# A change to a kernel

A Trainium2 kernel in raw Bass. Each change is traced through the code before it is run; then its result is given, and at the end why.

## The inputs

From the reference program:

~~~python
kernel_name = 'mk_conv_seq_d2_conv_nchw96_r2_7472c2'
~~~

The reference program's inputs, by name, type and shape:

~~~text
x: float32 [8, 48, 96, 96]
L0_conv_w_f: float32 [192, 96, 3, 3]
L0_conv_b_f: float32 [192]
L0_conv_w_b: float32 [192, 96, 3, 3]
L0_conv_b_b: float32 [192]
L0_conv_w_proj: float32 [48, 96]
L0_conv_gamma: float32 [48]
L0_conv_beta: float32 [48]
L1_conv_w_pw1: float32 [288, 48]
L1_conv_bn1_g: float32 [288]
L1_conv_bn1_b: float32 [288]
L1_conv_bn1_m: float32 [288]
L1_conv_bn1_v: float32 [288]
L1_conv_w_dw: float32 [288, 1, 3, 3]
L1_conv_bnd_g: float32 [288]
L1_conv_bnd_b: float32 [288]
L1_conv_bnd_m: float32 [288]
L1_conv_bnd_v: float32 [288]
L1_conv_w_pw2: float32 [48, 288]
L1_conv_bn2_g: float32 [48]
L1_conv_bn2_b: float32 [48]
L1_conv_bn2_m: float32 [48]
L1_conv_bn2_v: float32 [48]
L1_conv_w_mask: float32 [1, 48]
L1_conv_b_mask: float32 [1]
L1_conv_w_sal: float32 [288, 48]
L1_conv_b_sal: float32 [288]
~~~

## The kernel

This version passes the check below. Parts that the changes do not touch are left out, as marked.

~~~python
from contextlib import ExitStack
import numpy as np
import concourse.bass as bass
from concourse import mybir
F32 = mybir.dt.float32
F32R = mybir.dt.float32r
I32 = mybir.dt.int32
ACT = mybir.ActivationFunctionType
ALU = mybir.AluOpType
AX = mybir.AxisListType
B, C, H, W = 8, 48, 96, 96
HB = B // 2
HC = 48
HID = 288
P = 128
LO, HI = 0, 64
PX = H * W
NH = HB * W
WP = W + 2
HG = 96
NG = HID // HG
TOPK = 144
EPS = 1e-5
S1, T1, TAP, SD, TD, W2, NPAR = 0, 1, 2, 11, 12, 13, 64
UNITS = 3
UC = 64
PE_TAPS = [0, 1]
ACT_TAPS = [2, 3]
DVE_TAPS = [4, 5, 6, 7, 8]
CH = 8
CPX = CH * W
NCH = H // CH
AGAIN = 6
PKR = 2 * UNITS * P
PKF = UNITS * P + UNITS * len(PE_TAPS) * P + UNITS * 13 + 2
# ... lines 36 to 248 stand in the diff
    with ExitStack() as ctx:
        def sem(name):
            return ctx.enter_context(nc.semaphore(name))
        wp = ctx.enter_context(nc.sbuf_tensor("wp", [P, 64], F32))
        h_in = [ctx.enter_context(nc.sbuf_tensor(f"h_in{n}", [P, ROWS, B, W], F32)) for n in range(BUFS)]
        ps = ctx.enter_context(nc.psum_tensor("proj", [P, TURN, 512], F32))
        wp_loaded, gaps_zero = sem("wp_loaded"), sem("gaps_zero")
        h_loaded = [sem(f"h_loaded{n}") for n in range(BUFS)]
        row_summed, row_kept, row_measured = sem("row_summed"), sem("row_kept"), sem("row_measured")
        block = ctx.enter_context(nc.Block())
        @block.sync
        def _(sp):
            sp.dma_start(wp[:], w_proj).then_inc(wp_loaded, 16)
            sp.wait_ge(gaps_zero, BUFS)
            def body(i, first):
                for n in range(BUFS):
                    r = TURN * i + ROWS * n
                    at_least(sp, row_summed, r - TURN + ROWS)
                    for d in range(2):
                        sp.dma_start(h_in[n][64 * d:64 * d + HC],
                                     h_rows[bass.ds(r, ROWS), d].rearrange("r c b w -> c r b w")).then_inc(h_loaded[n], 16)
# ... lines 270 to 273 left out
        def _(pe):
            pe.wait_ge(wp_loaded, 16)
            def body(i, first):
                for k in range(TURN):
                    if k % ROWS == 0:
                        pe.wait_ge(h_loaded[k // ROWS], 32 * i + 32)
                    at_least(pe, row_kept, TURN * (i - 1) + k + 1)
                    for half in range(2):
                        mm = nc.tensor.matmul(ps[64 * half:64 * half + 64, k, 0:NH], wp[:],
                                              h_in[k // ROWS][:, k % ROWS, HB * half:HB * half + HB, :],
                                              start=True, stop=True)
                    mm.then_inc(row_summed, 1)
# ... lines 286 to 297 left out
        def _(dve):
            for n in range(BUFS):
                nc.vector.memset(h_in[n][:], 0.0).then_inc(gaps_zero, 1)
            with dve.Fori(0, H // TURN) as i:
                for k in range(TURN):
                    dve.wait_ge(row_kept, TURN * i + k + 1)
                    nc.vector.bn_stats(stats[:, bass.ds((TURN * i + k) * 6, 6)],
                                       y[:, :, bass.ds(TURN * i + k, 1), :]).then_inc(row_measured, 1)
            dve.wait_ge(row_measured, H)
def residual(nc, y, stats, consts, norms, x_lanes, x1_lanes, sums, folded):
    PART = 16 * W
    PARTS = HB * PX // PART
    BUFS = 4
    REPEATED = AGAIN * CPX // PART
    with ExitStack() as ctx:
        def sb(name, shape, dt=F32):
            return ctx.enter_context(nc.sbuf_tensor(name, shape, dt))
        def sem(name):
            return ctx.enter_context(nc.semaphore(name))
# ... lines 317 to 323 left out
        x_in = [sb(f"x_in{n}", [P, PART]) for n in range(BUFS)]
        part_sums = sb("part_sums", [P, PARTS])
        ps = ctx.enter_context(nc.psum_tensor("moment_ps", [P, 2], F32))
        pairing_loaded, nv_loaded, x_gaps = sem("pairing_loaded"), sem("nv_loaded"), sem("x_gaps")
        x_loaded = [sem(f"x2_loaded{n}") for n in range(BUFS)]
        x1_stored = [sem(f"x1_stored{n}") for n in range(BUFS)]
        step, averaged, rooted, relued, added = (sem(n) for n in ("step", "averaged", "rooted", "relued", "added"))
        block = ctx.enter_context(nc.Block())
        @block.sync
        def _(sp):
            sp.dma_start(pairing[:], consts[:, 0:P]).then_inc(pairing_loaded, 16)
            sp.dma_start(nv[:], norms).then_inc(nv_loaded, 16)
            sp.wait_ge(x_gaps, BUFS)
            def load(i, n):
                for half in range(2):
                    sp.dma_start(x_in[n][64 * half:64 * half + C],
                                 x_lanes[half, :, bass.ds((BUFS * i + n) * PART, PART)]).then_inc(x_loaded[n], 16)
# ... lines 341 to 347 left out
        def _(pool):
            def store(i, n, at):
                pool.wait_ge(added, BUFS * i + n + 1)
                pool.dma_start(x1_lanes[:, bass.ds(at * PART, PART)], x_in[n][:]).then_inc(x1_stored[n], 16)
# ... lines 352 to 361 left out
        def _(pe):
            pe.wait_ge(pairing_loaded, 16)
            pe.wait_ge(step, 3)
            nc.tensor.matmul(ps[:], pairing[:], moments[:], start=True, stop=True).then_inc(averaged, 1)
        @block.scalar
        def _(act):
            act.wait_ge(step, 6)
            nc.scalar.activation(root[:], tmp[:], ACT.Sqrt).then_inc(rooted, 1)
            act.wait_ge(step, 13)
            with act.Fori(0, PARTS // BUFS) as i:
                for n in range(BUFS):
                    at = y[:].rearrange("p b r w -> p (b r w)")[:, bass.ds((BUFS * i + n) * PART, PART)]
# ... lines 374 to 376 left out
        def _(dve):
            for n in range(BUFS):
                nc.vector.memset(x_in[n][:], 0.0).then_inc(x_gaps, 1)
            count = [0]
            def then(ins):
                count[0] += 1
                ins.then_inc(step, 1)
                dve.wait_ge(step, count[0])
# ... lines 385 to 393 left out
            nc.vector.tensor_scalar(ratio[:, 0:1], half_stat[:, 0:1], half_stat[:, 0:1], -1.0, ALU.mult,
                                    ALU.mult).then_inc(x_gaps, 1)
# ... lines 396 to 405 left out
            nc.vector.tensor_tensor(tmp[:], folded[:, 0, :], nv[:, 3, :], ALU.mult).then_inc(x_gaps, 1)
            dve.wait_ge(x_gaps, BUFS + 3)
            then(nc.vector.tensor_tensor(folded[:, 1, :], nv[:, 2, :], tmp[:], ALU.subtract))
            with dve.Fori(0, PARTS // BUFS) as i:
                for n in range(BUFS):
                    dve.wait_ge(relued, BUFS * i + n + 1)
                    dve.wait_ge(x_loaded[n], 32 * i + 32)
                    at = y[:].rearrange("p b r w -> p (b r w)")[:, bass.ds((BUFS * i + n) * PART, PART)]
# ... lines 414 to 417 left out
def selection(nc, consts, w_sal, b_sal, hid, w_pw1, sums, folded, packs_r, packs_f, passes):
    PASSES = 2
    NU = PASSES * UNITS
    with ExitStack() as ctx:
        def sb(name, shape, dt=F32):
            return ctx.enter_context(nc.sbuf_tensor(name, shape, dt))
        def sem(name):
            return ctx.enter_context(nc.semaphore(name))
        cst = sb("cst", [P, 3 * P + HG + NU * UC])
        ident, ones = cst[:, P:2 * P], cst[:, 2 * P:3 * P]
        before = cst[:, 3 * P:3 * P + HG]
# ... lines 429 to 434 left out
        spread = [sb(f"spread{n}", [HG, NG, HG]) for n in range(2)]
# ... lines 436 to 443 left out
        ps_s = ctx.enter_context(nc.psum_tensor("ps_s", [P, NG, B], F32))
        ps_b = [ctx.enter_context(nc.psum_tensor(f"ps_b{n}", [P, 512], F32)) for n in range(2)]
        ps_p = ctx.enter_context(nc.psum_tensor("ps_p", [P, NG, B], F32))
        ps_t = ctx.enter_context(nc.psum_tensor("ps_t", [P, B], F32))
        ps_w = ctx.enter_context(nc.psum_tensor("ps_w", [P, 512], F32))
        ps_q = ctx.enter_context(nc.psum_tensor("ps_q", [P, 512], F32))
        loaded, dve_did, pe_did, act_did = (sem(n) for n in ("s_loaded", "dve_did", "pe_did", "act_did"))
        stored = [sem(f"pk_stored{n}") for n in range(2)]
# ... lines 452 to 462 left out
        def _(dve):
# ... lines 464 to 500 left out
            for pair in range(HB):
# ... lines 502 to 507 left out
                for q in range(PASSES):
# ... lines 509 to 513 left out
                    for half in range(2):
                        lanes = slice(64 * half, 64 * half + 64)
                        src = ps_w[lanes, 0:NU * UC].rearrange("p (u r) -> p u r", u=NU)[:, UNITS * q:UNITS * q + UNITS, :]
# ... lines 517 to 522 left out
                    for half in range(2):
                        lanes = slice(64 * half, 64 * half + 64)
                        src = ps_w[lanes, 0:NU * UC].rearrange("p (u r) -> p u r", u=NU)[:, UNITS * q:UNITS * q + UNITS, :]
                        do(nc.vector.tensor_tensor(r[lanes, 1, :, lanes], src, r[lanes, 0, :, lanes], ALU.subtract), False)
                    for u in range(UNITS):
                        for k, tap in enumerate(PE_TAPS):
                            at = PK_DIAG + (u * len(PE_TAPS) + k) * P
                            col = PK_PAR + u * 13 + TAP + tap
# ... lines 531 to 544 left out
        def _(pe):
# ... lines 546 to 550 left out
            for g in range(NG):
                for half in range(2):
                    mm = nc.tensor.matmul(ps_s[0:HG, g, HB * half:HB * half + HB], ws[:, half, g, :], sums[:],
# ... lines 554 to 563 left out
            first = True
            for g in range(NG):
                for k in range(g + 1):
                    nc.tensor.matmul(ps_p[0:HG, g, :], (before if k == g else ones)[0:HG, 0:HG], chosen[:, k, :],
                                     start=first, stop=(g == NG - 1 and k == g), skip_group_check=True)
                    first = False
# ... lines 570 to 611 left out
def bottleneck(nc, w_mask, b_mask, x1_lanes, out_lanes, packs_r, packs_f, passes):
    AHEAD = 3
    NT = len(DVE_TAPS)
    with ExitStack() as ctx:
        def sb(name, shape, dt=F32):
            return ctx.enter_context(nc.sbuf_tensor(name, shape, dt))
        def sem(name):
            return ctx.enter_context(nc.semaphore(name))
# ... lines 620 to 634 left out
        zeros = sb("zeros", [P, UNITS, WP])
        z = sb("z", [P, CPX])
        zm = sb("zm", [P, CPX])
        ps1 = [ctx.enter_context(nc.psum_tensor(f"ps1_{n}", [P, 2, 512], F32)) for n in range(2)]
        psd = ctx.enter_context(nc.psum_tensor("psd", [P, 2, 512], F32))
        ps2 = ctx.enter_context(nc.psum_tensor("ps2", [P, 2, 512], F32))
# ... lines 641 to 683 left out
        def _(sp):
# ... lines 685 to 695 left out
            def one_pass(q):
                before = x1_lanes if q == 0 else out_lanes
                def cols(pair, k):
# ... lines 699 to 705 left out
                def store(pair, Ci, k, n):
                    sp.wait_ge(out_done, Ci + 1)
                    sp.dma_start(out_lanes[:, cols(pair, k)], outb[n][:]).then_inc(out_stored[n], 16)
# ... lines 709 to 736 left out
        def _(pe):
# ... lines 738 to 742 left out
            def pw1(Ci, n, pp, u):
# ... lines 744 to 754 left out
                for m in range(2):
                    for i, (w, v) in enumerate(((hi, xh[n]), (hi, xl[n]), (lo, xh[n]))):
                        mm = nc.tensor.matmul(ps1[u % 2][:, m, 0:NH], w, v[:, m * NH:(m + 1) * NH],
                                              start=(i == 0), stop=(i == 2))
                mm.then_inc(pw1_done, 1)
            def taps(Ci, slot, pp, j):
                if j == 0:
                    pe.wait_ge(above_done, Ci + 1)
                pe.wait_ge(psd_read, 3 * Ci + j)
                for m in range(2):
                    for i, tap in enumerate(PE_TAPS):
                        at = PK_DIAG + (j * len(PE_TAPS) + i) * P
                        mm = nc.tensor.matmul(psd[:, m, 0:NH], pk_f[pp][:, at:at + P], window(j, slot, tap)[:, m],
                                              start=(i == 0), stop=(i == len(PE_TAPS) - 1))
                mm.then_inc(taps_done, 1)
            def pw2(Ci, pp, j):
# ... lines 771 to 773 left out
                for m in range(2):
                    mm = nc.tensor.matmul(ps2[:, m, 0:NH], pk_f[pp][:, j * P:(j + 1) * P], h2[j][:, m * NH:(m + 1) * NH],
                                          start=(j == 0), stop=(j == UNITS - 1), skip_group_check=True)
                mm.then_inc(pw2_done, 1)
            def step(Pi, k, pack, slot, third):
# ... lines 779 to 802 left out
        def _(act):
# ... lines 804 to 809 left out
            def high(Ci, n, loads):
                act.wait_ge(x1_in[n], loads)
                act.wait_ge(pw1_done, 4 * Ci - 8)
                nc.scalar.activation(xh[n][:], x1[n][:], ACT.Copy).then_inc(xh_done, 1)
# ... lines 814 to 821 left out
            def prods(Ci, slot, pp, j):
# ... lines 823 to 825 left out
                for i, tap in enumerate(ACT_TAPS):
                    nc.scalar.activation(rows(prod[j][i][:]), window(j, slot, tap), ACT.Copy,
                                         scale=par(pp, j, TAP + tap)).then_inc(prod_done, 1)
# ... lines 829 to 838 left out
            def step(Pi, k, pack, slot, third):
# ... lines 840 to 867 left out
        def _(dve):
# ... lines 869 to 876 left out
            nc.vector.tensor_tensor(wm[1][:], wm_raw[:], wm[0][:], ALU.subtract).then_inc(wm_split, 1)
# ... lines 878 to 897 left out
            def masked(Ci, n):
                dve.wait_ge(z_done, Ci + 1)
                dve.wait_ge(out_done, Ci)
                nc.vector.tensor_tensor(zm[:], z[:], mask[n][:], ALU.mult).then_inc(zm_done, 1)
            def step(Pi, k, pack, slot, third):
# ... lines 903 to 920 left out
        def _(pool):
# ... lines 922 to 927 left out
            nc.gpsimd.memset(zeros[:], 0.0).then_inc(borders, 1)
            nc.gpsimd.memset(h1[:], 0.0).then_inc(borders, 1)
            pool.wait_ge(borders, 2)
            def low(Ci, n):
                pool.wait_ge(xh_done, Ci + 1)
                nc.gpsimd.tensor_tensor(xl[n][:], x1[n][:], xh[n][:], ALU.subtract).then_inc(xl_done, 1)
            def halo(Ci, n):
                prev = (n + 2) % 3
                pool.wait_ge(relu1_done, 3 * Ci + 3)
                last, first = h1[:, :, prev, CH, 1:1 + W], h1[:, :, n, 1, 1:1 + W]
                nc.gpsimd.tensor_tensor(h1[:, :, prev, CH + 1, 1:1 + W], first, zeros[:, :, 0:W], ALU.add).then_inc(below_done, 1)
                nc.gpsimd.tensor_tensor(h1[:, :, n, 0, 1:1 + W], last, zeros[:, :, 0:W], ALU.add).then_inc(above_done, 1)
            def edge(Ci, n):
                prev = (n + 2) % 3
                pool.wait_ge(relu1_done, 3 * Ci + 3)
                nc.gpsimd.tensor_tensor(h1[:, :, prev, CH + 1, :], zeros[:], zeros[:], ALU.add).then_inc(below_done, 1)
                nc.gpsimd.tensor_tensor(h1[:, :, n, 0, :], zeros[:], zeros[:], ALU.add).then_inc(above_done, 1)
            def add_pair(Ui, j):
                pool.wait_ge(prod_done, 2 * Ui + 2)
                nc.gpsimd.tensor_tensor(prod[j][0][:], prod[j][0][:], prod[j][1][:], ALU.add).then_inc(pair_sum, 1)
            def gather(Ui, j):
# ... lines 949 to 951 left out
                nc.gpsimd.tensor_tensor(full[j][:], acc[j][:], prod[j][0][:], ALU.add).then_inc(full_done, 1)
            def add_base(Ci, n, loads):
# ... lines 954 to 956 left out
                nc.gpsimd.tensor_tensor(outb[n][:], zm[:], base[n][:], ALU.add).then_inc(out_done, 1)
            def step(Pi, k, pack, slot, third):
                Ci, nxt = chunk0(Pi) + k, (slot + 2) % 3
                inside = not (isinstance(k, int) and k == 0)
                add_pair(3 * Ci, 0)
                if inside:
                    gather(3 * Ci - 1, 2)
                add_pair(3 * Ci + 1, 1)
                low(Ci + 3, slot)
                gather(3 * Ci, 0)
                add_pair(3 * Ci + 2, 2)
                if isinstance(k, int) and k == NCH - 2:
                    edge(Ci + 2, nxt)
                else:
                    halo(Ci + 2, nxt)
                gather(3 * Ci + 1, 1)
                if inside:
                    add_base(Ci - 1, nxt, nth(Pi, third if slot else third - 1))
            for k in range(3):
                low(AHEAD + k, k)
# ... lines 977 to 988 stand in the diff
        sums = sb("sums", [P, HB])
        folded = sb("folded", [P, 2, 8])
        passes = sb("passes", [1, 1], I32)
        with ExitStack() as own:
            y = own.enter_context(nc.sbuf_tensor("y", [P, HB, H, W], F32))
            stats = own.enter_context(nc.sbuf_tensor("stats", [P, 6 * H], F32))
            projection(nc, h_rows, w_proj, y, stats)
            residual(nc, y, stats, consts, norms, x_lanes, x1_lanes, sums, folded)
        selection(nc, consts, w_sal, b_sal, hid, w_pw1, sums, folded, packs_r, packs_f, passes)
        bottleneck(nc, w_mask, b_mask, x1_lanes, out, packs_r, packs_f, passes)
def kernel(x, L0_conv_w_f, L0_conv_b_f, L0_conv_w_b, L0_conv_b_b, L0_conv_w_proj, L0_conv_gamma, L0_conv_beta,
           L1_conv_w_pw1, L1_conv_bn1_g, L1_conv_bn1_b, L1_conv_bn1_m, L1_conv_bn1_v, L1_conv_w_dw,
           L1_conv_bnd_g, L1_conv_bnd_b, L1_conv_bnd_m, L1_conv_bnd_v, L1_conv_w_pw2,
           L1_conv_bn2_g, L1_conv_bn2_b, L1_conv_bn2_m, L1_conv_bn2_v, L1_conv_w_mask, L1_conv_b_mask,
           L1_conv_w_sal, L1_conv_b_sal):
    import concourse.bacc as bacc
    from concourse.bass_utils import run_bass_kernel_spmd
    def arr(a):
        return np.ascontiguousarray(a)
    def halves(a):
        out = np.zeros((P,) + a.shape[1:], np.float32)
# ... lines 1010 to 1027 stand in the diff
    norms = np.zeros((P, 4, 8), np.float32)
    for kind, (one, mid, two) in enumerate(((L1_conv_bn1_v, L1_conv_bnd_v, L1_conv_bn2_v),
                                            (L1_conv_bn1_g, L1_conv_bnd_g, L1_conv_bn2_g),
                                            (L1_conv_bn1_b, L1_conv_bnd_b, L1_conv_bn2_b),
                                            (L1_conv_bn1_m, L1_conv_bnd_m, L1_conv_bn2_m))):
        norms[0:HG, kind, 0:NG] = arr(one).reshape(NG, HG).T
        norms[0:HG, kind, NG:2 * NG] = arr(mid).reshape(NG, HG).T
        norms[:, kind, 6] = halves(arr(two))
    norms[:, 1, 7] = halves(arr(L0_conv_gamma))
    norms[:, 2, 7] = halves(arr(L0_conv_beta))
    units = 2 * UNITS
    consts = np.zeros((P, 3 * P + HG + units * UC), np.float32)
    for half in range(2):
        for other in range(2):
            consts[64 * half + np.arange(C), 64 * other + np.arange(C)] = 0.5
    consts[np.arange(P), P + np.arange(P)] = 1.0
    consts[:, 2 * P:3 * P] = 1.0
    consts[0:HG, 3 * P:3 * P + HG] = np.triu(np.ones((HG, HG), np.float32), 1)
    place = np.full((units, UC), -2.0, np.float32)
    place[:, :C] = np.arange(units * C).reshape(units, C)
    consts[:, 3 * P + HG:] = place.reshape(-1)
    w_sal = np.zeros((P, 2, NG, HG), np.float32)
    sal_t = arr(L1_conv_w_sal).T.reshape(C, NG, HG)
    w_sal[LO:LO + C, 0] = sal_t
    w_sal[HI:HI + C, 1] = sal_t
    b_sal = arr(arr(L1_conv_b_sal).reshape(NG, HG).T)
    hid = np.zeros((HG, NG, NPAR), np.float32)
    hid[:, :, TAP:TAP + 9] = arr(L1_conv_w_dw).reshape(NG, HG, 9).transpose(1, 0, 2)
    hid[:, :, W2:W2 + C] = arr(L1_conv_w_pw2).T.reshape(NG, HG, C).transpose(1, 0, 2)
    w_pw1 = np.zeros((HG, NG, 64), np.float32)
    w_pw1[:, :, :C] = arr(L1_conv_w_pw1).reshape(NG, HG, C).transpose(1, 0, 2)
    w_mask = np.zeros((P, P), np.float32)
    w_mask[LO:LO + C, LO:LO + C] = arr(L1_conv_w_mask).reshape(C, 1)
    w_mask[HI:HI + C, HI:HI + C] = arr(L1_conv_w_mask).reshape(C, 1)
    b_mask = np.zeros((P, 1), np.float32)
    b_mask[:] = arr(L1_conv_b_mask)
    x = arr(x)
# ... lines 1065 to 1071 stand in the diff
    args = [nc.dram_tensor(name, a.shape, mybir.dt.from_np(a.dtype), kind="ExternalInput").ap() for name, a in ins.items()]
    args.append(nc.dram_tensor("out", (P, HB * PX), F32, kind="ExternalOutput").ap())
    build(nc, *args)
    r = run_bass_kernel_spmd(nc, [ins], core_ids=[0])
    got = r.results[0]["out"].reshape(2, 64, HB, H, W)[:, :C]
    return np.ascontiguousarray(got.transpose(0, 2, 1, 3, 4).reshape(B, C, H, W))
~~~

## The check

Each version is built for the chip and then run in the instruction-level simulator with its race detector on. The run must end, and the outputs must be finite and agree with the reference within bounds. A version can fail by a data race, a semaphore race, a deadlock, NaN or inf, wrong values, a read of memory that it has not written, or a refusal by the build. The simulator fills memory that was never written with NaN and refuses most reads of bytes that still belong to an earlier tile. The race detector takes semaphore waits and drains, with what follows from them, as order. Queue order serves between TensorE's matmuls and transposes, except in the row-tile case below; on another engine it does not order a compute instruction's write after an earlier compute instruction's read, whatever the distance. It also counts as data races, when nothing orders them, two engines on one PSUM bank and 32-partition quadrant, reads included; two matmuls from different row tiles of one tiling mode into one bank and quadrant; and two Pool instructions in which different Q7 cores both read or both write the same 16 partitions, the cores being counted from each operand's start partition. A wait on an engine's compute instruction covers its earlier compute instructions. Most reads of SBUF or PSUM bytes last written under another tensor's name are refused, padding included.

## Change 1, to the kernel above

~~~diff
--- before.py
+++ after.py
@@ -36,213 +36,263 @@
 PK_DIAG = UNITS * P
 PK_PAR = PK_DIAG + UNITS * len(PE_TAPS) * P
 PK_S2 = PK_PAR + UNITS * 13
+KINDS = ((0, 1), (1, 4), (4, 7))
 def at_least(eng, sem, value):
     if not isinstance(value, int) or value > 0:
         eng.wait_ge(sem, value)
-def recurrence(nc, x_rows, w_gates, h_rows):
+def recurrence(nc, x_rows, w_gates, w_kinds, h_rows, x_split):
     STEPS = H
+    PASSES = 7
+    FULL = B * WP
+    AHEAD_X = 2
     with ExitStack() as ctx:
         def sb(name, shape, dt=F32):
             return ctx.enter_context(nc.sbuf_tensor(name, shape, dt))
         def sem(name):
             return ctx.enter_context(nc.semaphore(name))
-        w_raw = sb("w_raw", [P, 12, P])
-        w_hi = sb("w_hi", [P, 12, P], F32R)
-        w_lo = sb("w_lo", [P, 12, P], F32R)
-        top = [[sb(f"top{d}{e}", [P, B, WP], F32R) for e in range(2)] for d in range(2)]
-        rest = [[sb(f"rest{d}{e}", [P, B, WP], F32R) for e in range(2)] for d in range(2)]
-        x_raw = [[sb(f"x_raw{d}{e}", [P, B, W]) for e in range(2)] for d in range(2)]
-        sig_if = [sb(f"sig_if{g}", [P, HB, W]) for g in range(4)]
-        tanh_g = [sb(f"tanh_g{g}", [P, HB, W]) for g in range(4)]
-        sig_o = [sb(f"sig_o{g}", [P, HB, W]) for g in range(4)]
-        i_g = [sb(f"i_g{g}", [P, HB, W]) for g in range(4)]
-        f_c = [sb(f"f_c{g}", [P, HB, W]) for g in range(4)]
-        cell = [sb(f"cell{g}", [P, HB, W]) for g in range(4)]
-        tanh_c = [sb(f"tanh_c{g}", [P, HB, W]) for g in range(4)]
-        h_new = [[sb(f"h_new{g}{e}", [P, HB, W]) for e in range(2)] for g in range(4)]
-        gates = [ctx.enter_context(nc.psum_tensor(f"gates{k}", [P, 2, 512], F32)) for k in range(2)]
-        w_loaded, w_split = sem("w_loaded"), sem("w_split")
-        x_loaded = [[sem(f"x_loaded{d}{e}") for e in range(2)] for d in range(2)]
-        h_stored = [[sem(f"h_stored{g}{e}") for e in range(2)] for g in range(4)]
-        zeroed, cells_zero = sem("zeroed"), sem("cells_zero")
+        kinds = sb("kinds", [P, 2, 3])
+        w_raw = sb("w_raw", [P, PASSES, 4, P])
+        w_high = sb("w_high", [P, PASSES, 4, P], F32R)
+        w_part = sb("w_part", [P, PASSES, 4, P])
+        w_all = sb("w_all", [P, PASSES, 4, P], F32R)
+        spread = [[sb(f"spread{d}{e}", [P, B, WP], F32R) for e in range(2)] for d in range(2)]
+        single = [[sb(f"single{d}{e}", [P, B, WP], F32R) for e in range(2)] for d in range(2)]
+        double = [[sb(f"double{d}{e}", [P, B, WP], F32R) for e in range(2)] for d in range(2)]
+        x_raw = [sb(f"x_raw{e}", [P, B, W]) for e in range(2)]
+        x_parts = [sb(f"x_parts{e}", [P, 2, B, WP], F32R) for e in range(2)]
+        sig_i, sig_f, tanh_g, sig_o, i_g, f_c, cell, tanh_c = (
+            [sb(f"{n}{p}", [P, HB, W]) for p in range(2)]
+            for n in ("sig_i", "sig_f", "tanh_g", "sig_o", "i_g", "f_c", "cell", "tanh_c"))
+        h_new = [[sb(f"h_new{p}{e}", [P, HB, W]) for e in range(2)] for p in range(2)]
+        gates = [ctx.enter_context(nc.psum_tensor(f"gates{k}", [P, 2, 512], F32)) for k in range(4)]
+        w_loaded = [sem(f"w_loaded{n}") for n in range(3)]
+        kinds_loaded, w_high_ready, w_part_ready, w_ready = (
+            sem(n) for n in ("kinds_loaded", "w_high_ready", "w_part_ready", "w_ready"))
+        raw_in = [sem(f"raw_in{e}") for e in range(2)]
+        split_stored = [sem(f"split_stored{e}") for e in range(2)]
+        x_in = [[sem(f"x_in{d}{e}") for e in range(2)] for d in range(2)]
+        h_stored = [[sem(f"h_stored{p}{e}") for e in range(2)] for p in range(2)]
+        raw_clear, parts_clear, zeroed, gates_zero = (sem(n) for n in ("raw_clear", "parts_clear", "zeroed", "gates_zero"))
         x_high, x_low = sem("x_high"), sem("x_low")
-        if_summed, go_summed = sem("if_summed"), sem("go_summed")
-        sif_ready, tg_ready, so_ready, tc_ready = (sem(n) for n in ("sif_ready", "tg_ready", "so_ready", "tc_ready"))
-        ig_fc_ready = sem("ig_fc_ready")
-        cell_ready, h_ready, hi_ready, lo_ready = (sem(n) for n in ("cell_ready", "h_ready", "hi_ready", "lo_ready"))
-        def halves(g):
-            return slice(HB * (g // 2), HB * (g // 2) + HB)
+        if_summed, go_summed, if_ready, tg_ready, so_ready = (
+            sem(n) for n in ("if_summed", "go_summed", "if_ready", "tg_ready", "so_ready"))
+        single_ready, double_ready, lo_ready = (sem(n) for n in ("single_ready", "double_ready", "lo_ready"))
+        fc_ready, ig_ready, cell_ready, tc_ready, h_ready = (
+            sem(n) for n in ("fc_ready", "ig_ready", "cell_ready", "tc_ready", "h_ready"))
+        def halves(p):
+            return slice(HB * p, HB * p + HB)
+        def lanes(d):
+            return slice(HI * d, HI * d + HC)
         def row(d, t):
             return t if d == 0 else t * -1 + (H - 1)
+        BOTH = slice(0, HI + HC)
         block = ctx.enter_context(nc.Block())
+        MID = STEPS // 4
         def turns(eng, body):
-            body(0, True, False)
-            with eng.Fori(1, STEPS // 2 - 1) as i:
-                body(i, False, False)
-            body(STEPS // 2 - 1, False, True)
+            body(0, True, False, False)
+            with eng.Fori(1, MID - 1) as i:
+                body(i, True, False, False)
+            body(MID - 1, False, True, False)
+            with eng.Fori(MID, STEPS // 2 - 1) as i:
+                body(i, False, True, False)
+            body(STEPS // 2 - 1, False, True, True)
         @block.sync
         def _(sp):
-            sp.dma_start(w_raw[:], w_gates).then_inc(w_loaded, 16)
-            for t in range(2):
+            def load_raw(b, e):
                 for d in range(2):
-                    sp.dma_start(x_raw[d][t][HI:HI + C], x_rows[row(d, t)]).then_inc(x_loaded[d][t], 16)
-            def store(t, e, g):
-                sp.wait_ge(h_ready, 4 * t + g + 1)
-                sp.dma_start(h_rows[row(g % 2, t), g % 2, :, halves(g), :],
-                             h_new[g][e][0:HC]).then_inc(h_stored[g][e], 16)
-            def body(i, first, last):
+                    sp.dma_start(x_raw[e][lanes(d)], x_rows[row(d, b)]).then_inc(raw_in[e], 16)
+            def store_split(b, e):
+                sp.wait_ge(x_low, b + 1)
+                sp.dma_start(x_split[b], x_parts[e][BOTH].bitcast(F32).rearrange("p s b w -> p (s b w)")
+                             ).then_inc(split_stored[e], 16)
+            def load_x(t, e, later):
+                for d in range(2):
+                    at_least(sp, go_summed, 4 * t - 5 + d)
+                    rows_at = x_split[t * -1 + (H - 1)] if later else x_split[t]
+                    lane = HI * (1 - d if later else d)
+                    parts = rows_at.rearrange("p (s f) -> p s f", s=2)
+                    def taps(first, step, count):
+                        return bass.AP(tensor=rows_at.tensor, offset=rows_at.offset + (2 * lane + first) * FULL,
+                                       ap=[[1, 3], [step * FULL, count], [1, FULL - 2]])
+                    def flat(a):
+                        return a.bitcast(F32).rearrange("p b w -> p (b w)")
+                    for to, src in (
+                            (flat(spread[d][e][0:48])[:, 0:FULL - 2], taps(2 * 40, 1, 16)),
+                            (flat(spread[d][e][48:96])[:, 0:FULL - 2], taps(2 * 32, 2, 16)),
+                            (flat(single[d][e][48:128]), parts[lane:lane + 40].rearrange("p s f -> (p s) f")),
+                            (flat(double[d][e][48:64]), parts[lane:lane + 16, 0]),
+                            (flat(double[d][e][112:128]), parts[lane + 16:lane + 32, 0])):
+                        sp.dma_start(to, src).then_inc(x_in[d][e], 16)
+            def store_h(t, p, e):
+                sp.wait_ge(h_ready, 2 * t + p + 1)
+                for d in range(2):
+                    sp.dma_start(h_rows[row(d, t), d, :, halves(p), :], h_new[p][e][lanes(d)]).then_inc(h_stored[p][e], 16)
+            sp.wait_ge(raw_clear, 2)
+            load_raw(0, 0)
+            for n, (a, b) in enumerate(KINDS):
+                sp.dma_start(w_raw[:, a:b], w_gates[:, a:b]).then_inc(w_loaded[n], 16)
+                if n == 0:
+                    sp.dma_start(kinds[:], w_kinds).then_inc(kinds_loaded, 16)
+                    load_raw(1, 1)
+            store_split(0, 0)
+            load_raw(2, 0)
+            store_split(1, 1)
+            sp.wait_ge(zeroed, 8)
+            sp.wait_ge(split_stored[0], 16)
+            load_x(0, 0, False)
+            def body(i, splits, meets, last):
                 for e in range(2):
                     t = 2 * i + e
-                    if not last:
-                        for d in range(2):
-                            sp.wait_ge(x_low, 2 * t + d + 1)
-                            sp.dma_start(x_raw[d][e][HI:HI + C],
-                                         x_rows[row(d, t + 2)]).then_inc(x_loaded[d][e], 16)
-                    for g in range(4):
-                        store(t, e, g)
+                    if not (last and e == 1):
+                        later = meets and not (isinstance(i, int) and i == MID - 1 and e == 0)
+                        if not later:
+                            sp.wait_ge(split_stored[1 - e], 16 * (i + 1 + e))
+                        elif isinstance(i, int) and i == MID - 1:
+                            for n in range(2):
+                                sp.wait_ge(split_stored[n], 16 * MID)
+                        load_x(t + 1, 1 - e, later)
+                    if splits:
+                        store_split(t + 2, e)
+                        load_raw(t + 3, 1 - e)
+                    if not (isinstance(i, int) and i == 0 and e == 0):
+                        store_h(t - 1, 1, 1 - e)
+                    store_h(t, 0, e)
             turns(sp, body)
-            for g in range(4):
+            store_h(STEPS - 1, 1, 1)
+            for p in range(2):
                 for e in range(2):
-                    sp.wait_ge(h_stored[g][e], 16 * STEPS // 2)
+                    sp.wait_ge(h_stored[p][e], 32 * STEPS // 2)
+            for e in range(2):
+                sp.wait_ge(raw_in[e], 32 * (MID + 1 - e))
         @block.tensor
         def _(pe):
-            pe.wait_ge(w_split, 2)
-            pe.wait_ge(zeroed, 1)
-            def body(i, first, last):
+            pe.wait_ge(zeroed, 12)
+            def body(i, splits, meets, last):
                 for k in range(8):
-                    e, g = k // 4, k % 4
-                    d = g % 2
+                    e, p, d = k // 4, k % 4 // 2, k % 2
                     t, s = 2 * i + e, 8 * i + k
-                    pe.wait_ge(x_low, 2 * t + d + 1)
-                    at_least(pe, hi_ready, s - 3)
-                    at_least(pe, lo_ready, s - 3)
-                    at_least(pe, so_ready, s - 1)
+                    if p == 0:
+                        pe.wait_ge(x_in[d][e], 80 * (i + 1))
+                    at_least(pe, so_ready, s - 3)
                     for m in range(2):
-                        n = 0
-                        for tap in range(3):
-                            at = (d * 3 + tap) * 2 + m
-                            a = top[d][e][0:112, halves(g), tap:tap + W]
-                            b = rest[d][e][0:112, halves(g), tap:tap + W]
-                            for w, v in ((w_hi, a), (w_lo, a), (w_hi, b)):
-                                mm = nc.tensor.matmul(gates[k % 2][:, m, 0:NH], w[0:112, at, :], v,
-                                                      start=(n == 0), stop=(n == 8))
-                                n += 1
+                        for n in range(PASSES):
+                            if isinstance(i, int) and i == 0 and k == 0 and m == 0 and n in (0, 1, 4):
+                                pe.wait_ge(w_ready, 1 + (n + 2) // 3)
+                            if m == 0 and n == 1:
+                                at_least(pe, single_ready, s - 3)
+                            if m == 0 and n == 4:
+                                at_least(pe, double_ready, s - 3)
+                                at_least(pe, lo_ready, s - 3)
+                            moving, tap = ((spread, 0) if n == 0 else (single, n - 1) if n < 4 else (double, n - 4))
+                            mm = nc.tensor.matmul(gates[k % 4][:, m, 0:NH], w_all[:, n, 2 * d + m, :],
+                                                  moving[d][e][:, halves(p), tap:tap + W],
+                                                  start=(n == 0), stop=(n == PASSES - 1))
                         mm.then_inc(go_summed if m else if_summed, 1)
             turns(pe, body)
         @block.scalar
         def _(act):
-            def gates_in(s, k):
-                act.wait_ge(if_summed, s + 1)
-                nc.scalar.activation(sig_if[k % 4][:], gates[k % 2][:, 0, 0:NH], ACT.Sigmoid).then_inc(sif_ready, 1)
-            def gates_out(s, k):
-                act.wait_ge(go_summed, s + 1)
-                nc.scalar.activation(tanh_g[k % 4][0:HC], gates[k % 2][0:HC, 1, 0:NH], ACT.Tanh).then_inc(tg_ready, 1)
-                nc.scalar.activation(sig_o[k % 4][HI:HI + HC], gates[k % 2][HI:HI + HC, 1, 0:NH],
-                                     ACT.Sigmoid).then_inc(so_ready, 1)
-            def cell_out(s, k):
-                act.wait_ge(cell_ready, s + 1)
-                nc.scalar.activation(tanh_c[k % 4][HI:HI + HC], cell[k % 4][HI:HI + HC], ACT.Tanh).then_inc(tc_ready, 1)
-            def body(i, first, last):
+            for n, (a, b) in enumerate(KINDS):
+                act.wait_ge(w_loaded[n], 16)
+                nc.scalar.activation(w_high[:, a:b], w_raw[:, a:b], ACT.Copy).then_inc(w_high_ready, 1)
+            act.wait_ge(gates_zero, 1)
+            def body(i, splits, meets, last):
                 for k in range(8):
+                    p, d = k % 4 // 2, k % 2
                     s = 8 * i + k
-                    gates_in(s, k)
-                    if not (first and k == 0):
-                        cell_out(s - 1, k + 7)
-                    gates_out(s, k)
+                    g = gates[k % 4]
+                    act.wait_ge(if_summed, s + 1)
+                    nc.scalar.activation(sig_i[p][lanes(d)], g[0:HC, 0, 0:NH], ACT.Sigmoid)
+                    nc.scalar.activation(sig_f[p][lanes(d)], g[HI:HI + HC, 0, 0:NH], ACT.Sigmoid).then_inc(if_ready, 1)
+                    act.wait_ge(go_summed, s + 1)
+                    nc.scalar.activation(tanh_g[p][lanes(d)], g[0:HC, 1, 0:NH], ACT.Tanh).then_inc(tg_ready, 1)
+                    nc.scalar.activation(sig_o[p][lanes(d)], g[HI:HI + HC, 1, 0:NH], ACT.Sigmoid).then_inc(so_ready, 1)
+                    if d == 1:
+                        q = 4 * i + k // 2
+                        act.wait_ge(cell_ready, q + 1)
+                        nc.scalar.activation(tanh_c[p][BOTH], cell[p][BOTH], ACT.Tanh).then_inc(tc_ready, 1)
             turns(act, body)
-            cell_out(4 * STEPS - 1, 7)
         @block.vector
         def _(dve):
-            dve.wait_ge(w_loaded, 16)
-            nc.vector.tensor_copy(w_hi[:], w_raw[:]).then_inc(w_split, 1)
-            dve.wait_ge(w_split, 1)
-            nc.vector.tensor_tensor(w_lo[:], w_raw[:], w_hi[:], ALU.subtract).then_inc(w_split, 1)
-            for g in range(4):
-                clear = nc.vector.memset(cell[g][HI:HI + HC], 0.0)
-            clear.then_inc(cells_zero, 1)
-            dve.wait_ge(cells_zero, 1)
-            def new_cell(s, k, first):
-                g = k % 4
-                dve.wait_ge(sif_ready, s + 1)
-                at_least(dve, cell_ready, s - 3)
-                nc.vector.tensor_tensor(f_c[g][HI:HI + HC], sig_if[g][HI:HI + HC], cell[g][HI:HI + HC],
-                                        ALU.mult).then_inc(ig_fc_ready, 1)
-                dve.wait_ge(tg_ready, s + 1)
-                nc.vector.tensor_tensor(i_g[g][HI:HI + HC], sig_if[g][0:HC], tanh_g[g][0:HC],
-                                        ALU.mult).then_inc(ig_fc_ready, 1)
-                dve.wait_ge(ig_fc_ready, 2 * s + 2)
-                nc.vector.tensor_tensor(cell[g][HI:HI + HC], f_c[g][HI:HI + HC], i_g[g][HI:HI + HC],
-                                        ALU.add).then_inc(cell_ready, 1)
-            def new_h(s, k, stored):
-                g, e = k % 4, k // 4
-                dve.wait_ge(tc_ready, s + 1)
-                dve.wait_ge(so_ready, s + 1)
-                at_least(dve, h_stored[g][e], stored)
-                at_least(dve, lo_ready, s - 7)
-                nc.vector.tensor_tensor(h_new[g][e][0:HC], sig_o[g][HI:HI + HC], tanh_c[g][HI:HI + HC],
-                                        ALU.mult).then_inc(h_ready, 1)
-                dve.wait_ge(h_ready, s + 1)
-                nc.vector.tensor_copy(top[g % 2][1 - e][0:HC, halves(g), 1:1 + W],
-                                      h_new[g][e][0:HC]).then_inc(hi_ready, 1)
-            def high_x(t, e, d, loaded):
-                dve.wait_ge(x_loaded[d][e], loaded)
-                at_least(dve, go_summed, 4 * t - 5 + d)
-                nc.vector.tensor_copy(top[d][e][HI:HI + C, :, 1:1 + W], x_raw[d][e][HI:HI + C]).then_inc(x_high, 1)
-            dve.wait_ge(zeroed, 1)
+            for e in range(2):
+                nc.vector.memset(x_raw[e][32:64], 0.0).then_inc(raw_clear, 1)
+                nc.vector.memset(x_parts[e][:].bitcast(F32), 0.0).then_inc(parts_clear, 1)
             for d in range(2):
-                high_x(0, 0, d, 16)
-            def body(i, first, last):
-                for k in range(8):
-                    s, e = 8 * i + k, k // 4
-                    if k > 0:
-                        new_h(s - 1, k - 1, 16 * i)
-                    elif not first:
-                        new_h(s - 1, 7, 16 * (i - 1))
-                    new_cell(s, k, first)
-                    if k % 4 < 2 and not (last and e == 1):
-                        high_x(2 * i + e + 1, 1 - e, k % 4, 16 * (i + 1 + e))
+                nc.vector.memset(single[d][0][:].bitcast(F32), 0.0).then_inc(zeroed, 1)
+                nc.vector.memset(double[d][0][:].bitcast(F32), 0.0).then_inc(zeroed, 1)
+            dve.wait_ge(parts_clear, 2)
+            def high_x(b, e, loaded, stored):
+                dve.wait_ge(raw_in[e], loaded)
+                at_least(dve, split_stored[e], stored)
+                nc.vector.tensor_copy(x_parts[e][BOTH, 0, :, 1:1 + W], x_raw[e][BOTH]).then_inc(x_high, 1)
+            def low_x0(b, e):
+                dve.wait_ge(x_high, b + 1)
+                nc.vector.tensor_tensor(x_parts[e][BOTH, 1, :, 1:1 + W], x_raw[e][BOTH],
+                                        x_parts[e][BOTH, 0, :, 1:1 + W], ALU.subtract).then_inc(x_low, 1)
+            for b in range(AHEAD_X):
+                high_x(b, b, 32, 0)
+                low_x0(b, b)
+            for a in (sig_i, sig_f, tanh_g, sig_o, cell):
+                for p in range(2):
+                    clear = nc.vector.memset(a[p][:] if a is cell else a[p][32:64], 0.0)
+            clear.then_inc(gates_zero, 1)
+            dve.wait_ge(kinds_loaded, 16)
+            for n, (a, b) in enumerate(KINDS):
+                dve.wait_ge(w_high_ready, n + 1)
+                nc.vector.tensor_scalar(w_part[:, a:b], w_high[:, a:b].bitcast(F32), kinds[:, 1, n:n + 1], None,
+                                        ALU.mult).then_inc(w_part_ready, 1)
+                dve.wait_ge(w_part_ready, n + 1)
+                nc.vector.scalar_tensor_tensor(w_all[:, a:b], w_raw[:, a:b], kinds[:, 0, n:n + 1], w_part[:, a:b],
+                                               ALU.mult, ALU.add).then_inc(w_ready, 1)
+            dve.wait_ge(gates_zero, 1)
+            def body(i, splits, meets, last):
+                for k in range(0, 8, 2):
+                    e, p = k // 4, k % 4 // 2
+                    t, s, q = 2 * i + e, 8 * i + k, 4 * i + k // 2
+                    dve.wait_ge(if_ready, s + 2)
+                    at_least(dve, cell_ready, q - 1)
+                    nc.vector.tensor_tensor(f_c[p][BOTH], sig_f[p][BOTH], cell[p][BOTH], ALU.mult).then_inc(fc_ready, 1)
+                    dve.wait_ge(tg_ready, s + 2)
+                    nc.vector.tensor_tensor(i_g[p][BOTH], sig_i[p][BOTH], tanh_g[p][BOTH], ALU.mult).then_inc(ig_ready, 1)
+                    dve.wait_ge(fc_ready, q + 1)
+                    dve.wait_ge(ig_ready, q + 1)
+                    nc.vector.tensor_tensor(cell[p][BOTH], f_c[p][BOTH], i_g[p][BOTH], ALU.add).then_inc(cell_ready, 1)
+                    if p == 0 and splits:
+                        high_x(t + AHEAD_X, e, 32 * (i + 2), 16 * (i + 1))
+                    dve.wait_ge(tc_ready, q + 1)
+                    dve.wait_ge(so_ready, s + 2)
+                    at_least(dve, h_stored[p][e], 32 * i)
+                    at_least(dve, lo_ready, s - 6)
+                    nc.vector.tensor_tensor(h_new[p][e][BOTH], sig_o[p][BOTH], tanh_c[p][BOTH], ALU.mult).then_inc(h_ready, 1)
+                    dve.wait_ge(h_ready, q + 1)
+                    for d in range(2):
+                        nc.vector.tensor_copy(single[d][1 - e][0:HC, halves(p), 1:1 + W],
+                                              h_new[p][e][lanes(d)]).then_inc(single_ready, 1)
+                        nc.vector.tensor_copy(double[d][1 - e][lanes(d), halves(p), 1:1 + W],
+                                              h_new[p][e][lanes(d)]).then_inc(double_ready, 1)
+            dve.wait_ge(zeroed, 12)
             turns(dve, body)
-            new_h(4 * STEPS - 1, 7, 16 * (STEPS // 2 - 1))
         @block.gpsimd
         def _(pool):
-            def done(n):
-                pool.wait_ge(cleared, n)
-            cleared = sem("cleared")
+            for d in range(2):
+                nc.gpsimd.memset(double[d][1][:].bitcast(F32), 0.0).then_inc(zeroed, 1)
+                nc.gpsimd.memset(single[d][1][:].bitcast(F32), 0.0).then_inc(zeroed, 1)
             for d in range(2):
                 for e in range(2):
-                    nc.gpsimd.memset(top[d][e][:].bitcast(F32), 0.0).then_inc(cleared, 1)
-                    nc.gpsimd.memset(rest[d][e][:].bitcast(F32), 0.0).then_inc(cleared, 1)
-            done(8)
-            for n in range(4):
-                nc.gpsimd.memset(top[n // 2][n % 2][32:64].bitcast(F32), 1.0).then_inc(cleared, 1)
-            done(12)
-            for n in range(4):
-                nc.gpsimd.memset(top[n // 2][n % 2][32:48].bitcast(F32), 0.0).then_inc(cleared, 1)
-            done(16)
-            nc.gpsimd.memset(x_raw[0][0][0:32, 0, 0:1], 0.0).then_inc(zeroed, 1)
-            def low_x(t, e, d):
-                pool.wait_ge(x_high, 2 * t + d + 1)
-                nc.gpsimd.tensor_tensor(rest[d][e][HI:HI + C, :, 1:1 + W], x_raw[d][e][HI:HI + C],
-                                        top[d][e][HI:HI + C, :, 1:1 + W], ALU.subtract).then_inc(x_low, 1)
-            def low_h(s, k):
-                g, e = k % 4, k // 4
-                pool.wait_ge(hi_ready, s + 1)
-                nc.gpsimd.tensor_tensor(rest[g % 2][1 - e][0:HC, halves(g), 1:1 + W], h_new[g][e][0:HC],
-                                        top[g % 2][1 - e][0:HC, halves(g), 1:1 + W],
-                                        ALU.subtract).then_inc(lo_ready, 1)
-            for d in range(2):
-                low_x(0, 0, d)
-            def body(i, first, last):
+                    nc.gpsimd.memset(spread[d][e][96:128].bitcast(F32), 1.0).then_inc(zeroed, 1)
+            def body(i, splits, meets, last):
                 for k in range(8):
-                    s, e = 8 * i + k, k // 4
-                    if k > 0:
-                        low_h(s - 1, k - 1)
-                    elif not first:
-                        low_h(s - 1, 7)
-                    if k % 4 < 2 and not (last and e == 1):
-                        low_x(2 * i + e + 1, 1 - e, k % 4)
+                    e, p, d = k // 4, k % 4 // 2, k % 2
+                    s = 8 * i + k
+                    pool.wait_ge(double_ready, s + 1)
+                    own, other = lanes(d), lanes(1 - d)
+                    nc.gpsimd.tensor_tensor(double[d][1 - e][other, halves(p), 1:1 + W], h_new[p][e][own],
+                                            double[d][1 - e][own, halves(p), 1:1 + W], ALU.subtract).then_inc(lo_ready, 1)
+                    if k % 4 == 1 and splits:
+                        b = 2 * i + e + AHEAD_X
+                        pool.wait_ge(x_high, b + 1)
+                        nc.gpsimd.tensor_tensor(x_parts[e][BOTH, 1, :, 1:1 + W], x_raw[e][BOTH],
+                                                x_parts[e][BOTH, 0, :, 1:1 + W], ALU.subtract).then_inc(x_low, 1)
             turns(pool, body)
-            low_h(4 * STEPS - 1, 7)
 def projection(nc, h_rows, w_proj, y, stats):
     ROWS, BUFS = 2, 4
     TURN = ROWS * BUFS
@@ -977,12 +1027,13 @@
             pool.sem_inc(above_done, 1)
             halo(AHEAD + 1, 1)
             run(pool, step)
-def build(nc, x_rows, x_lanes, w_gates, w_proj, norms, consts, w_sal, b_sal, hid, w_pw1, w_mask, b_mask, out):
+def build(nc, x_rows, x_lanes, w_gates, w_kinds, w_proj, norms, consts, w_sal, b_sal, hid, w_pw1, w_mask, b_mask, out):
     h_rows = nc.dram_tensor("h_rows", [H, 2, HC, B, W], F32).ap()
     x1_lanes = nc.dram_tensor("x1_lanes", [P, HB * PX + AGAIN * CPX], F32).ap()
     packs_r = nc.dram_tensor("packs_r", [2 * HB + 1, P, PKR], F32).ap()
     packs_f = nc.dram_tensor("packs_f", [2 * HB + 1, P, PKF], F32).ap()
-    recurrence(nc, x_rows, w_gates, h_rows)
+    x_split = nc.dram_tensor("x_split", [H // 2, HI + C, 2 * B * WP], F32).ap()
+    recurrence(nc, x_rows, w_gates, w_kinds, h_rows, x_split)
     with ExitStack() as ctx:
         def sb(name, shape, dt=F32):
             return ctx.enter_context(nc.sbuf_tensor(name, shape, dt))
@@ -1010,18 +1061,32 @@
         out[LO:LO + C] = a
         out[HI:HI + C] = a
         return out
-    w_gates = np.zeros((P, 12, P), np.float32)
+    w_gates = np.zeros((P, 7, 2, 2, P), np.float32)
     for d, (w, b) in enumerate(((L0_conv_w_f, L0_conv_b_f), (L0_conv_w_b, L0_conv_b_b))):
-        w, b = arr(w), arr(b)
-        for tap in range(3):
-            for m in range(2):
-                at = (d * 3 + tap) * 2 + m
-                for col, gate in ((0, 2 * m), (64, 2 * m + 1)):
-                    g = slice(HC * gate, HC * gate + HC)
-                    w_gates[0:HC, at, col:col + HC] = w[g, C:, 1, tap].T
-                    w_gates[HI:HI + C, at, col:col + HC] = w[g, :C, 1, tap].T
-                    if tap == 1:
-                        w_gates[HC, at, col:col + HC] = b[g]
+        w, b = arr(w)[:, :, 1], arr(b)
+        for m in range(2):
+            for col, gate in ((0, 2 * m), (64, 2 * m + 1)):
+                g = slice(HC * gate, HC * gate + HC)
+                cols = slice(col, col + HC)
+                for tap in range(3):
+                    wx, wh = w[g, :C, tap].T, w[g, C:, tap].T
+                    w_gates[16 * tap:16 * tap + 16, 0, d, m, cols] = np.repeat(wx[40:48], 2, axis=0)
+                    w_gates[48 + 16 * tap:64 + 16 * tap, 0, d, m, cols] = wx[32:48]
+                    w_gates[0:HC, 1 + tap, d, m, cols] = wh
+                    w_gates[48:128, 1 + tap, d, m, cols] = np.repeat(wx[0:40], 2, axis=0)
+                    w_gates[0:HC, 4 + tap, d, m, cols] = wh
+                    w_gates[HI:HI + HC, 4 + tap, d, m, cols] = wh
+                    w_gates[48:64, 4 + tap, d, m, cols] = wx[0:16]
+                    w_gates[112:128, 4 + tap, d, m, cols] = wx[16:32]
+                w_gates[96:98, 0, d, m, cols] = b[g]
+    w_gates = w_gates.reshape(P, 7, 4, P)
+    w_kinds = np.zeros((P, 2, 3), np.float32)
+    w_kinds[48:96, 0, 0] = 1.0
+    w_kinds[97, 0, 0] = 1.0
+    w_kinds[0:HC, 0, 1] = 1.0
+    w_kinds[48:64, 0, 2] = 1.0
+    w_kinds[112:128, 0, 2] = 1.0
+    w_kinds[:, 1] = 1.0 - 2.0 * w_kinds[:, 0]
     w_proj = np.zeros((P, 64), np.float32)
     w_proj[0:HC, 0:C] = arr(L0_conv_w_proj)[:, :HC].T
     w_proj[HI:HI + HC, 0:C] = arr(L0_conv_w_proj)[:, HC:].T
@@ -1065,7 +1130,7 @@
     ins = {
         "x_rows": arr(x.transpose(2, 1, 0, 3)),
         "x_lanes": arr(x.reshape(2, HB, C, PX).transpose(0, 2, 1, 3).reshape(2, C, HB * PX)),
-        "w_gates": w_gates, "w_proj": w_proj, "norms": norms, "consts": consts, "w_sal": w_sal, "b_sal": b_sal,
+        "w_gates": w_gates, "w_kinds": w_kinds, "w_proj": w_proj, "norms": norms, "consts": consts, "w_sal": w_sal, "b_sal": b_sal,
         "hid": hid, "w_pw1": w_pw1, "w_mask": w_mask, "b_mask": b_mask,
     }
     nc = bacc.Bacc("TRN2", target_bir_lowering=False, num_devices=1)
~~~

### Trace

1. The diff, hunk by hunk.
- Hunk 1 rewrites `recurrence`: seven passes of 128 rows, new tiles `w_all`, `spread`, `single`, `double`, `x_parts`; four `gates` tensors of two banks; new semaphores, with `zeroed` and `x_low` each raised by two engines.
- Hunk 2 adds the DRAM tensor `x_split` [48, 112, 1568].
- Hunk 3 repacks `w_gates` to [128, 7, 4, 128] and adds `w_kinds`.
- Hunk 4 adds `w_kinds` to `ins`, in the position `build` expects.

2. Space. PSUM: 4 × 2 = 8 banks, all of them, released when `recurrence` ends. SBUF per partition: weights 4 × 14336, moving tiles 12 × 3136, `x_raw` 6144, `x_parts` 12544, gate tiles 16 × 1536, `h_new` 6144. The sum is 144384 bytes plus `kinds`, well under 208 KiB.

3. Values. `kinds[:,0]`=1 gives `raw - high` (low weight); 0 gives `high`.
- Pass 0: rows 0:48 are high weights on `taps(80,1,16)`, channels 40-47 with both parts interleaved, matching `np.repeat`. Rows 48:96 are low weights on the high part of channels 32-47. Rows 96 and 97 are bias high and low on ones.
- Passes 1-3: low weight on h high; high weight on both parts of channels 0-39.
- Passes 4-6: high weight on h high and h low; low weight on channels 0-15 and 16-31.
All three products are present for every channel. `x_split[b]` holds row b in lane 0 and row 95-b in lane 64. For t=48, d=0, `later` reads `x_split[47]`, lane 64, which is row 48, the row wanted.

4. Unwritten bytes? `spread` rows 0:96 receive columns 0:782; the matmul's last column is 7·98+95 = 781. `x_raw[32:64]` is cleared and `raw_clear` 2 precedes the loads. `x_parts` is fully cleared, with `parts_clear` 2 awaited. Partitions 48:64 of the gate tiles are cleared under `gates_zero`, awaited by ScalarE and VectorE. `f_c`, `i_g`, `tanh_c`, `h_new` are written over `BOTH` before being read. Every read finds a writer under its own name.

5. x pipeline counts. `splits` holds for i=0..22, so b runs 2..47 and `load_raw` reaches 48. `raw_in[0]` gets 25 × 32 and `raw_in[1]` 24 × 32, equal to `32 * (MID + 1 - e)`. At t=0, `high_x(2,0,64,16)` needs load 2 and store 0, both issued in the prologue. `load_raw(t+3,1-e)` follows the wait `x_low >= t+3`, which covers both readers of row t+1. `load_x(t+1)` waits 16(i+1+e): t=1 gives 32 on `split_stored[0]`, rows 0 and 2. At i=23, e=1 both reach 384. The first two `x_low` increments are VectorE's; Pool's follow `double_ready`, raised later on VectorE, so that sequence has a single order.

6. Moving tiles. `load_x` issues five DMAs for each d, 80 per load on `x_in[d][e]`, and TensorE waits `80 * (i + 1)`. Overwrite: `load_x(t+1)` waits `go_summed >= 4t-1+d`; at t=1, d=0 that is 3, step s=2, the last reader of buffer 0. VectorE's copies into buffer 1-e follow `so_ready >= s+2`, behind ScalarE's `go_summed` wait, so step t-1's matmuls are complete. TensorE's `single_ready`, `double_ready`, `lo_ready >= s-3` name step s-4, same p and d. DMA partitions (48:128; 48:64 and 112:128) are disjoint from the engine-written lanes.

7. PSUM and gate tiles. `so_ready >= s-3` frees `gates[k % 4]`; ScalarE reads bank 0 while TensorE writes bank 1. ScalarE's rewrite of `sig_i[p]` follows `if_summed`, behind `single_ready >= s-3`, which is later on VectorE than its reads. `cell_ready >= q-1` guards `f_c` and `i_g`. `lo_ready >= s-6` and `h_stored >= 32*i` guard `h_new`. `w_ready` waits give 1, 2, 3 for n = 0, 1, 4.

8. Pool cores. The memset of `double[d][1]` starts at partition 0 and the later subtraction writes from 64 for d=0, so different cores write those partitions. The pair is ordered through `dve.wait_ge(zeroed, 12)` and then `double_ready`. Inside the loop each region is always written from the same start partition.

9. Deadlock? SP's turn t waits on step t's `x_low` and `h_ready`. Step t needs `x_in` and `raw_in` issued in turn t-1, and h stores of step t-2 issued no later than turn t-1. The final 1536 equals 48 × 32. No cycle forms.

10. `zeroed`. VectorE adds 4 (`single[d][0]`, `double[d][0]`), Pool adds 8, and neither engine waits on the other before its memsets. TensorE and VectorE wait for 12, the full count. SP has `sp.wait_ge(zeroed, 8)`, an intermediate count. Which increments make 8? VectorE first runs four other memsets (768, 1568, 768, 1568 elements) while Pool starts at once, so the eighth increment can complete any split from Pool 8 + 0 to 4 + 4, depending on timing.
Is the data at risk? `store_split(0,0)` waited `x_low >= 1`, raised after VectorE's four memsets. At SP's wait those four are therefore already counted, and 8 implies at least Pool's first four, which `load_x(1,1)` needs; it has no `go_summed` wait (values -1 and 0). By arithmetic the bytes are safe. The threshold itself is still reached by different sets of increments from two unordered engines, and SP's only order behind Pool's memsets before `load_x(1,1)` is this wait. Whether the detector subtracts the increments SP already knows of, the Trainium skill does not say.

11. Builder. The hand-built `taps` pattern [3,16,782] into a [48,782] destination, with a register offset inside `Fori`, depends on builder code that is not printed. The last dimension is contiguous, SBUF partitions come from dim 0, and the bitcasts avoid a cast on the SP queue. Two-input VectorE and Pool instructions start both inputs at the same partition.

12. Weighing. Values, space, banks and steady-state waits close. The one open place is `sp.wait_ge(zeroed, 8)`, met in the prologue before any matmul depends on it, and it fits a wait that different increments can meet. A build refusal of `taps` would come earlier but is not supported by any printed line. If the detector credits the `x_low` wait, the version passes, the riskiest access being `load_x(1,1)`, closed by that same line. The forecast is a semaphore race.

Verdict before the run: it fails with a semaphore race (chance of passing: 38 in 100).

### Result

The version failed with a data race.

~~~text
RaceCondition: Serialization hazard (Pool instruction with Q7 core 6 writing SBUF partitions 96-111 then Pool instruction with Q7 core 0 writing SBUF partitions 96-111): the earlier instruction is Pool instruction #8 and engine Pool is only synchronized with Pool instructions through #4 when the current instruction issues; two Q7 cores both reading, or both writing, the same 16 SBUF partitions at the same time can corrupt data and hang the Pool engine (seen on trn2 hardware). Make the Pool engine wait for the earlier instruction's completion before it issues the current one.
Earlier instruction:
I-2268 :  PL Memset out=[dt.float32@single11_set:[[784, 128], [1, 784]]] mode=Const constant=0  update:S[zeroed]++1
Current instruction:
I-2269 :  PL Memset out=[dt.float32@spread00_set+75264:[[784, 32], [1, 784]]] mode=Const constant=1065353216  update:S[zeroed]++1
~~~

## Trying a fix

I-2268 clears `single[1][1]` from partition 0, so core 6 writes 96-111. The next memset, `spread[0][0][96:128]`, starts at 96, so core 0 writes them. Pool reaches it knowing its instructions only through #4, not #8: the change prints no wait between the two memset loops. Pool must wait for its first four memsets, but `zeroed` also counts VectorE's four, so here these get their own count, `cleared`. `zeroed` then totals 8, SP's threshold included. The same slip stands in `body`: the `x_parts` subtraction uses `BOTH`, cores 4-6 on 64-111, while neighbouring subtractions put cores 0-2 there. `x_high` is raised before `double_ready`, so it orders neither side. A `lo_ready` wait before it and an `x_low` wait after it close both.

~~~diff
--- before.py
+++ after.py
@@ -74,4 +74,5 @@
         h_stored = [[sem(f"h_stored{p}{e}") for e in range(2)] for p in range(2)]
         raw_clear, parts_clear, zeroed, gates_zero = (sem(n) for n in ("raw_clear", "parts_clear", "zeroed", "gates_zero"))
+        cleared = sem("cleared")
         x_high, x_low = sem("x_high"), sem("x_low")
         if_summed, go_summed, if_ready, tg_ready, so_ready = (
@@ -167,5 +168,5 @@
         @block.tensor
         def _(pe):
-            pe.wait_ge(zeroed, 12)
+            pe.wait_ge(zeroed, 8)
             def body(i, splits, meets, last):
                 for k in range(8):
@@ -270,11 +271,12 @@
                         nc.vector.tensor_copy(double[d][1 - e][lanes(d), halves(p), 1:1 + W],
                                               h_new[p][e][lanes(d)]).then_inc(double_ready, 1)
-            dve.wait_ge(zeroed, 12)
+            dve.wait_ge(zeroed, 8)
             turns(dve, body)
         @block.gpsimd
         def _(pool):
             for d in range(2):
-                nc.gpsimd.memset(double[d][1][:].bitcast(F32), 0.0).then_inc(zeroed, 1)
-                nc.gpsimd.memset(single[d][1][:].bitcast(F32), 0.0).then_inc(zeroed, 1)
+                nc.gpsimd.memset(double[d][1][:].bitcast(F32), 0.0).then_inc(cleared, 1)
+                nc.gpsimd.memset(single[d][1][:].bitcast(F32), 0.0).then_inc(cleared, 1)
+            pool.wait_ge(cleared, 4)
             for d in range(2):
                 for e in range(2):
@@ -291,6 +293,8 @@
                         b = 2 * i + e + AHEAD_X
                         pool.wait_ge(x_high, b + 1)
+                        pool.wait_ge(lo_ready, s + 1)
                         nc.gpsimd.tensor_tensor(x_parts[e][BOTH, 1, :, 1:1 + W], x_raw[e][BOTH],
                                                 x_parts[e][BOTH, 0, :, 1:1 + W], ALU.subtract).then_inc(x_low, 1)
+                        pool.wait_ge(x_low, b + 1)
             turns(pool, body)
 def projection(nc, h_rows, w_proj, y, stats):
~~~

Pool passes `cleared` at its full 4 before any `spread` memset, and `zeroed` at 8 is now every increment from VectorE and Pool, so the three waits cover all clears, those under `cleared` through Pool's order. In `body` both new waits name finished counts of earlier instructions, so no cycle forms. The cost is one more semaphore. What remains is a fault the first stop hid, in the SP loads with register offsets or in the values. Chance of passing: 77 in 100.

The patched version passed the check.

The run confirms that the patched version passes; it was not run on a chip. The patch cures the fault by completion order and keeps the seven-pass layout. The body waits were not tested alone, so their need is not proven. "The cost is one more semaphore" is incomplete: Pool also gains three waits on itself, and gives up overlap between its four full-tile clears and the `spread` clears, and around each `x_parts` subtraction.

## Why change 1 failed

The rule comes from the check: two unordered Pool instructions may not both write, or both read, the same 16 partitions from different Q7 cores, and the tensors need not be the same. In the original kernel `done(8)` separated the full-tile memsets from those on `[32:64]`; the change removed it. The Trainium skill's "GPSIMD Engine Reference" agrees that consecutive Pool instructions do not hold the cores apart.

The trace in hindsight. Step 8 took up the right rule but paired instructions by tensor: "The memset of `double[d][1]` starts at partition 0 and the later subtraction writes from 64". It assumed that only shared bytes conflict and never compared neighbouring memsets. Step 1 also left the removed `done(8)` unlisted.

"Inside the loop each region is always written from the same start partition" rests on the same assumption. At `k % 4 == 1` the subtraction reads `h_new[p][e][own]` from partition 64, core 0 on 64-79. The `x_parts` subtraction then reads `BOTH` from 0, core 4 on 64-79, with no Pool completion wait. This is likely a second race; no run tested it alone.

Step 12's "The one open place" was therefore false. The semaphore race that it forecast was not seen, but no run tested it: the first stopped at Pool's memsets, and in the patched version 8 is the full count. An uncounted increment is safe when it is ordered after the wait or after the counted increments. By step 10, VectorE's four are in before SP waits, so 8 implies at least Pool's first four. Pool's other four follow those in its own order, though nothing orders them after VectorE's. The wait thus guarantees the clears that `load_x(1, 1)` needs; whether the check would have reported it stays open. The sums in steps 2, 5 and 9 recount correctly.

To carry over. When a change adds Pool instructions or removes Pool's waits on itself, compute the core for each 16-partition group from each operand's start partition, for all Pool instructions with no completion order between them, whatever the tensors. Where two different cores both read or both write one group, that order is needed, by Pool's own wait or drain, or by a chain of waits through another engine.
